# A change to a kernel

A Trainium2 kernel in raw Bass. Each change is traced through the code before it is run; then its result is given, and at the end why.

## The inputs

From the reference program:

~~~python
kernel_name = 'mk_audio_tower_d2_tok_audfeat256_r4_2e3963'
~~~

The reference program's inputs, by name, type and shape:

~~~text
x: float32 [128, 256, 64]
L0_tok_w: float32 [5, 1, 64]
L0_tok_b: float32 [64]
L0_tok_gamma: float32 [64]
L0_tok_beta: float32 [64]
L0_tok_alpha: float32 [64]
L0_attn_W: float32 [64, 64]
L0_ffn_Wq_pk: float32 [64, 512]
L0_ffn_pk_keys: float32 [2, 64, 8, 32]
L0_ffn_Wq: float32 [64, 512]
L0_ffn_keys_table: float32 [32768, 64]
L0_ffn_values_table: float32 [32768, 64]
L0_ffn_Wo: float32 [512, 64]
L1_attn_Wqkv: float32 [64, 192]
L1_attn_Wout: float32 [64, 64]
L1_attn_bout: float32 [64]
L1_attn_gamma: float32 [64]
L1_attn_beta: float32 [64]
L1_ffn_gamma: float32 [64]
L1_ffn_beta: float32 [64]
L1_ffn_Wr: float32 [64, 8]
L1_ffn_br: float32 [8]
L1_ffn_W1: float32 [8, 64, 128]
L1_ffn_b1: float32 [8, 128]
L1_ffn_W2: float32 [8, 128, 64]
L1_ffn_b2: float32 [8, 64]
~~~

## The kernel

This version passes the check below. Parts that the changes do not touch are left out, as marked.

~~~python
from collections import namedtuple
from contextlib import ExitStack
import numpy as np
import concourse.bass as bass
from concourse import mybir
F32 = mybir.dt.float32
F16 = mybir.dt.float16
BF16 = mybir.dt.bfloat16
U32 = mybir.dt.uint32
I32 = mybir.dt.int32
ALU = mybir.AluOpType
ACT = mybir.ActivationFunctionType
AX = mybir.AxisListType
B, T_IN, C = 128, 256, 64
TAPS, STRIDE = 5, 2
T = T_IN // STRIDE
PAIRS = B // 2
HEADS, SIDES, SUBKEYS, DKEY = 8, 2, 64, 32
GROUPS = SIDES * HEADS
TOPK = 16
KV = 2 * C
E, HID = 8, 128
L1_HEADS = 8
NEG = -3.0e38
FLOOR = -1000.0
CHOSEN = float(np.exp(16.5))
EPS_TOK, EPS = 1e-3, 1e-5
Q_SCALE = C ** -0.5
DENSE = 6
GATHERED = HEADS - DENSE
PICKS = GATHERED * TOPK
CHUNKS = SUBKEYS * SUBKEYS // 128
BEATS = DENSE * CHUNKS
HALF = SUBKEYS // 2
LAYOUTS = 4
MAP_OF = (1, 4, 3, 2)
PER_LAYOUT = CHUNKS // LAYOUTS
QUAD = 4
QUADS = BEATS // QUAD
TAB_RING = 4
EW_RING = 12
PS_RING = 3
MASK_AT = 1.5
LAG = 9
RING = 4
MOV_RING = 2 + DENSE % 2
HALF_TABLE = SUBKEYS * SUBKEYS // 2
SEGMENTS = []
# ... lines 49 to 53 left out
CAND = _off
CANDP = CAND + CAND % 4
ROWS = {}
# ... lines 57 to 62 left out
ROW_WORDS = _at
Pair = namedtuple("Pair", "n half par")
def spread(first, last, hops):
    hops = [(hop.split(":") + ["1"])[:2] for hop in hops.split()]
    shares = [float(share) for _, share in hops]
    return {name: first + (last - first) * sum(shares[:k]) / sum(shares[:-1]) for k, (name, _) in enumerate(hops)}
TAIL_END = LAG + 6
SELECT_AT = 6
UNITS_END = SELECT_AT + 0.4 * BEATS
SELECT_END = CHUNKS * (DENSE - 1) + 4
SELECT_US = 66.0
UNIT_US = 9.35
def at_select(us):
    if us < 4 * UNIT_US:
        return SELECT_AT + (UNITS_END - SELECT_AT) * us / (4 * UNIT_US)
    return UNITS_END + (SELECT_END - UNITS_END) * (us - 4 * UNIT_US) / (SELECT_US - 4 * UNIT_US)
def at_unit(u, us):
    return at_select(UNIT_US * u + us)
FRONT = spread(at_unit(3, 0) + 2, BEATS - 2,
               "xin_tr:3 x2t:3 conv:8 stats:6 mean:6 dev:20 var:16 root1:4 h0:8 root2:3 xh1:4 gram:2 gram_copy:2 "
               "attn_m:2 attn_m_copy:2 attn0:2 h1:4 root3:3 xh2:4 xh2_tr")
def at_prep(d, beat):
    return CHUNKS * ((d - 1) % DENSE) + LAG + beat
FILLS = ((0, 1), (1, 3), (3, 5))
FILL_AT = (0.25, 6.25, 8.25)
FIRST_FILL_AT = (5.25, 8.25, 10.25)
def at_fill(d, part):
    return at_prep(d, (FILL_AT if d > 0 else FIRST_FILL_AT)[part])
EARLY = {"queries": 1, "q_copy": 2.4}
BACK = spread(TAIL_END + 1, BEATS - 5,
# ... lines 93 to 96 left out
SUMS_AT = SELECT_END + 0.5
GATHER_AT = SUMS_AT + 7 - BEATS
GATHER_STEP = (BEATS - 28) / (2 * GATHERED * TOPK)
def mov_slot(d):
    return 2 if DENSE % 2 and d == DENSE - 1 else d % 2
def at_weigh(m, part):
    return at_gather(m + 1, 0) + 5 + 0.72 * TOPK * GATHER_STEP * part / 4
def at_gather(m, k):
    return GATHER_AT + GATHER_STEP * (TOPK * m + k)
def at_add(m):
    return SUMS_AT + 7.5 * m
def after_dense(d):
    ready = CHUNKS * (d + 1) + LAG
    return ready + 0.7, ready + 3.25
BANK_ORDER = [k for _, k in sorted([(after_dense(d)[1] % BEATS, ("dense", d)) for d in range(DENSE)]
                                   + [(at_fill(d, i), ("map", 3 * d + i))
                                      for d in range(DENSE) for i in range(3)])]
def bank_use(pair, kind, k):
    at = BANK_ORDER.index((kind, k))
    period = pair.n + (kind == "dense" and k == DENSE - 1) - (kind == "map" and k < 3)
    before = 2 + len(BANK_ORDER) * period + at
    if not isinstance(period, int):
        return before
    if period < 0:
        return k
    if period == 0:
        return before + (at <= BANK_ORDER.index(("dense", DENSE - 1)))
    if period == PAIRS - 1:
        return before - sum(BANK_ORDER.index(("map", i)) < at for i in range(3))
    return 2 + len(BANK_ORDER) * period - 3 if period == PAIRS else before
def interleave(*chains):
    due = [[next(chain, None), chain] for chain in chains]
    while True:
        left = [d for d in due if d[0] is not None]
        if not left:
            return
        nearest = min(left, key=lambda d: d[0])
        nearest[0] = next(nearest[1], None)
def over_pairs(eng, front, select, prep, tail, back, weigh, sums, dense):
    def period(own, before, ahead, later):
        chains = []
        if before is not None:
            chains.append(tail(before))
        if own is not None:
            chains.append(prep(own))
        if before is not None:
            chains.append(back(before))
        if ahead is not None:
            chains.append(select(ahead))
        if later is not None:
            chains.append(front(later))
        if own is not None:
            chains += [weigh(own), sums(own), dense(own)]
        interleave(*chains)
    def numbered(n):
        return Pair(n, n // 2, n % 2) if 0 <= n < PAIRS else None
    interleave(front(numbered(0)))
    interleave(select(numbered(0)), front(numbered(1)))
    period(numbered(0), None, numbered(1), numbered(2))
    with eng.Fori(0, (PAIRS - 4) // 4) as it:
        for q in range(4):
            period(*(Pair(4 * it + q + k, 2 * it + (q + k) // 2, (q + k) % 2) for k in (1, 0, 2, 3)))
    for n in range(PAIRS - 3, PAIRS + 1):
        period(numbered(n), numbered(n - 1), numbered(n + 1), numbered(n + 2))
def positive(value):
    return not isinstance(value, int) or value > 0
def build(nc, x, rows, conv_m, attn_w_src, wqpk_t, keys_t, wq, table, wo, wqkv, wout, wr, w1, b1_t, w2, dense_t, out):
    ctx = ExitStack()
    def sb(name, shape, dt=F32):
        return ctx.enter_context(nc.sbuf_tensor(name, shape, dt))
    def sem(name):
        return ctx.enter_context(nc.semaphore(name))
    def psum(name, shape):
        return ctx.enter_context(nc.psum_tensor(name, shape, F32))
# ... lines 171 to 184 left out
    eps_ln = sb("eps_ln", [T, 1])
    rank_sel = sb("rank_sel", [128, CHUNKS, 128], F16)
    piece_sel = sb("piece_sel", [128, PER_LAYOUT, 128], F16)
    conv_sb = sb("conv_sb", [128, 3, C])
    attn_w = sb("attn_w", [128, 128])
    score_w = sb("score_w", [128, GROUPS * SUBKEYS])
    wq_sb = sb("wq_sb", [128, HEADS * C])
# ... lines 192 to 198 left out
    def rc(name):
        a, b = ROWS[name]
        return row[:, a:b]
    def rc2(name):
        return rc(name)[:, None, :].to_broadcast([T, 2, C])
# ... lines 204 to 253 left out
    rank_hot = [sb(f"rank_hot{p}", [T, TOPK, SIDES, SUBKEYS], F16) for p in range(2)]
    mov = [sb(f"mov{d}", [128, 1 + LAYOUTS, 2 * T], F16) for d in range(MOV_RING)]
    tab = sb("tab", [128, TAB_RING, QUAD, KV])
    ew = sb("ew", [128, EW_RING, 4 * T])
    dense_t_sb = sb("dense_t_sb", [128, 2 * T])
    gath = sb("gath", [T, RING, TOPK, KV])
    wqpk_sb = gath[0:DKEY, 0, :, :]
# ... lines 261 to 307 left out
    y_e = attn_o[:, :, :, :].rearrange("t p a b -> t p (a b)").rearrange("t p (e c) -> t p e c", e=E)
    y_sum = z
    h_out = [sb(f"h_out{p}", [T, 2, C]) for p in range(2)]
    p_s = [psum(f"p_s{k}", [128, 512]) for k in range(PS_RING)]
    p_g = psum("p_g", [128, 512])
    p_d = psum("p_d", [128, 512])
    p_f = psum("p_f", [128, 512])
# ... lines 315 to 317 left out
    pool_ones = sem("pool_ones")
    pool_consts = sem("pool_consts")
# ... lines 320 to 352 left out
    bank_free = sem("bank_free")
    pieces_ready = sem("pieces_ready")
    ranks_ready = sem("ranks_ready")
    map_tr = sem("map_tr")
    tab_loaded = [sem(f"tab_loaded{k}") for k in range(TAB_RING)]
    pair_mm = sem("pair_mm")
    dense_e_ready = sem("dense_e_ready")
    dense_w_ready = sem("dense_w_ready")
    quad_done = sem("quad_done")
    dense_out_ready = sem("dense_out_ready")
    dense_tr = sem("dense_tr")
    q_mm = sem("q_mm")
# ... lines 365 to 404 left out
    out_done = [sem(f"out_done{p}") for p in range(2)]
    waits_passed = sem("waits_passed")
    N_CONST_DMAS = 14
    BUILT = 10
    POOL_CONSTS = 14
    def hold(eng, s, value):
        eng.wait_ge(s, value)
        eng.sem_inc(waits_passed, 1)
    x_pairs = x.rearrange("(n p) (t k) c -> n t p (k c)", p=2, k=2)
    out_pairs = out.rearrange("(n p) t c -> n t p c", p=2)
    def of_pair(pairs, n):
        return pairs[n] if isinstance(n, int) else pairs[bass.ds(n, 1)].rearrange("o t p j -> (o t) p j")
    block = ctx.enter_context(nc.Block())
    @block.sync
    def _(sp):
        for dst, src in ((row[:, :], rows), (attn_w[:, :], attn_w_src), (wqpk_sb, wqpk_t), (keys_sb, keys_t),
                         (conv_sb[:, :, :], conv_m), (wq_sb[:, :], wq), (wo_sb[:, :, :], wo),
                         (wqkv_sb[:, :, :], wqkv), (wout_sb[:, :, :], wout), (wr_sb[:, :], wr),
                         (w1_sb[:, :, :], w1)):
            sp.dma_start(dst, src).then_inc(consts_loaded, 16)
        def load(pair):
            if positive(pair.n - 1 if isinstance(pair.n, int) else pair.n):
                hold(sp, xin_tr, pair.n - 1)
            sp.dma_start(xin[pair.par][:, :, :], of_pair(x_pairs, pair.n)).then_inc(x_loaded[pair.par], 16)
        def tables(pair):
            for u in range(QUADS):
                d, q = divmod(u, CHUNKS // QUAD)
                free = QUADS * pair.n + u - TAB_RING + 1
                if positive(free):
                    hold(sp, quad_done, free)
                sp.dma_start(tab[:, u % TAB_RING, :, :], dense_t[d, :, QUAD * q:QUAD * q + QUAD, :]
                             ).then_inc(tab_loaded[u % TAB_RING], 16)
        def store(pair):
            hold(sp, out_ready, pair.n + 1)
            sp.dma_start(of_pair(out_pairs, pair.n), h_out[pair.par][:, :, :]).then_inc(out_done[pair.par], 16)
        load(Pair(0, 0, 0))
        load(Pair(1, 0, 1))
        load(Pair(2, 1, 0))
        tables(Pair(0, 0, 0))
        with sp.Fori(0, (PAIRS - 4) // 2) as it:
            for q in range(2):
                load(Pair(2 * it + q + 3, it + q + 1, 1 - q))
                tables(Pair(2 * it + q + 1, it + q, 1 - q))
                store(Pair(2 * it + q, it, q))
        load(Pair(PAIRS - 1, (PAIRS - 1) // 2, 1))
        for n in range(PAIRS - 3, PAIRS):
            tables(Pair(n, n // 2, n % 2))
            store(Pair(n - 1, (n - 1) // 2, (n - 1) % 2))
        store(Pair(PAIRS - 1, (PAIRS - 1) // 2, 1))
        for p in range(2):
            sp.wait_ge(out_done[p], 16 * (PAIRS // 2) + 16)
    @block.gpsimd
    def _(pool):
        G = nc.gpsimd
        G.memset(ident[:, :], 0.0).then_inc(pool_ones, 1)
        G.memset(causal[:, :], 0.0).then_inc(pool_ones, 1)
        G.memset(blocks[:, :], 1.0).then_inc(pool_ones, 1)
        G.memset(mean_w[:, :], 1.0 / 128).then_inc(pool_ones, 1)
        G.memset(x2t[:, :, :].rearrange("q p t -> q (p t)"), 0.0).then_inc(pool_ones, 1)
        G.memset(attn_m[:, :], 0.0).then_inc(pool_ones, 1)
        G.memset(cand_i[:, :, :].rearrange("t g c -> t (g c)"), 0.0).then_inc(pool_ones, 1)
        G.memset(eps_tok[:, :], EPS_TOK).then_inc(pool_ones, 1)
        G.memset(rank_sel[:, :, :].rearrange("k c m -> k (c m)"), 1.0).then_inc(pool_ones, 1)
        G.memset(piece_sel[:, :, :].rearrange("k c m -> k (c m)"), 1.0).then_inc(pool_ones, 1)
        pool.wait_ge(pool_ones, BUILT)
        G.affine_select(out=ident[:, :], in_=ident[:, :], pattern=[[-1, 128]], compare_op=ALU.not_equal,
                        fill=1.0, base=0, channel_multiplier=1).then_inc(pool_consts, 1)
        G.affine_select(out=causal[:, :], in_=causal[:, :], pattern=[[-1, T]], compare_op=ALU.is_ge,
                        fill=NEG, base=0, channel_multiplier=1).then_inc(pool_consts, 1)
        b8 = blocks[:, :].rearrange("r (g j) -> r g j", g=2 * L1_HEADS)
        G.affine_select(out=b8, in_=b8, pattern=[[-8, 2 * L1_HEADS], [0, 8]], compare_op=ALU.is_ge,
                        fill=0.0, base=0, channel_multiplier=1).then_inc(pool_consts, 1)
        pool.wait_ge(pool_consts, 3)
        G.affine_select(out=b8, in_=b8, pattern=[[8, 2 * L1_HEADS], [0, 8]], compare_op=ALU.is_ge,
                        fill=0.0, base=7, channel_multiplier=-1).then_inc(pool_consts, 1)
        G.iota(iota_k[:, :], pattern=[[1, SUBKEYS]], base=0, channel_multiplier=0,
               allow_small_or_imprecise_dtypes=True).then_inc(pool_consts, 1)
        G.iota(iota_c[:, :], pattern=[[1, CANDP]], base=0, channel_multiplier=0,
               allow_small_or_imprecise_dtypes=True).then_inc(pool_consts, 1)
        G.iota(iota_e[:, :], pattern=[[1, E]], base=0, channel_multiplier=0,
               allow_small_or_imprecise_dtypes=True).then_inc(pool_consts, 1)
        G.iota(table_base[:, :], pattern=[[2 * HALF_TABLE, GATHERED]], base=HALF_TABLE, channel_multiplier=0,
               allow_small_or_imprecise_dtypes=True).then_inc(pool_consts, 1)
        G.iota(rank_left[:, :], pattern=[[-1, TOPK]], base=TOPK, channel_multiplier=0,
               allow_small_or_imprecise_dtypes=True).then_inc(pool_consts, 1)
        G.memset(eps_ln[:, :], EPS).then_inc(pool_consts, 1)
        pool.wait_ge(pool_consts, 10)
        G.tensor_copy(ident_bf[:, :], ident[:, :]).then_inc(pool_consts, 1)
        G.tensor_copy(ident_h[:, :], ident[:, :]).then_inc(pool_consts, 1)
        b4 = blocks[:, :].rearrange("r (p g j) -> r p g j", p=2, g=L1_HEADS)
        G.tensor_tensor(head_of[:, :], b4[:, 0, :, 0], b4[:, 1, :, 0], ALU.add).then_inc(pool_ones, 1)
        pool.wait_ge(pool_consts, 12)
        pool.wait_ge(pool_ones, BUILT + 1)
        for h1 in range(2):
            for h0 in range(2):
                first = PER_LAYOUT * (2 * h1 + h0)
                side0 = rank_sel[0:SUBKEYS, first:first + PER_LAYOUT, :].rearrange("k c (l i) -> k (c l) i", i=HALF)
                G.affine_select(out=side0, in_=side0, pattern=[[0, HALF], [-1, HALF]], compare_op=ALU.is_equal,
                                fill=0.0, base=-HALF * h0, channel_multiplier=1).then_inc(pool_ones, 1)
        pool.wait_ge(pool_ones, BUILT + 5)
        for h1 in range(2):
            for h0 in range(2):
                first = PER_LAYOUT * (2 * h1 + h0)
                side1 = rank_sel[SUBKEYS:128, first:first + PER_LAYOUT, :].rearrange("k c (l i) -> k (c l) i", i=HALF)
                G.affine_select(out=side1, in_=side1, pattern=[[-1, HALF], [0, HALF]], compare_op=ALU.is_equal,
                                fill=0.0, base=-HALF * h1, channel_multiplier=1).then_inc(pool_ones, 1)
        pool.wait_ge(pool_ones, BUILT + 9)
        for part in range(4):
            rows_of = piece_sel[HALF * part:HALF * part + HALF, :, :].rearrange("k c (l i) -> k (c l) i", i=HALF)
            G.affine_select(out=rows_of, in_=rows_of, pattern=[[-(part // 2), HALF], [part // 2 - 1, HALF]],
                            compare_op=ALU.is_equal, fill=0.0, base=0, channel_multiplier=1).then_inc(pool_ones, 1)
            pool.wait_ge(pool_ones, BUILT + 10 + part)
        pool.wait_ge(consts_loaded, 16 * N_CONST_DMAS)
        G.affine_select(out=attn_w[:, :], in_=attn_w[:, :], pattern=[[1, 128]], compare_op=ALU.is_gt,
                        fill=0.0, base=0, channel_multiplier=-1).then_inc(pool_consts, 1)
        pool.sem_inc(pool_consts, 1)
        def gather(pair):
            for m in range(2 * GATHERED):
                p, h = divmod(m, GATHERED)
                if h == 0:
                    yield at_gather(m, 0) - 0.2
                    hold(pool, idx_ready, 2 * pair.n + p + 1)
                if positive(2 * GATHERED * pair.n + m - RING + 1):
                    yield at_gather(m, 0) - 0.1
                    hold(pool, summed, 2 * GATHERED * pair.n + m - RING + 1)
                slot = (2 * GATHERED * pair.par + m) % RING
                for k in range(TOPK):
                    yield at_gather(m, k)
                    at = TOPK * h + k
                    beat = BEATS * pair.n + int(at_gather(m, k))
                    if not isinstance(beat, int) or beat > 0:
                        hold(pool, pair_mm, beat)
                    G.indirect_dma_start(
                        out=gath[:, slot, k, :], out_offset=None, in_=table[:, :],
                        in_offset=bass.IndirectOffsetOnAxis(ap=idx[pair.par][:, p, at:at + 1], axis=0),
                    ).then_inc(gathered[pair.par][m], 16)
        def add_up(pair, m):
            p, h = divmod(m, GATHERED)
            slot = (2 * GATHERED * pair.par + m) % RING
            head = 2 * GATHERED * pair.n + m
            hold(pool, scaled, head + 1)
            for i, half in enumerate((8, 4, 2)):
                if i > 0:
                    hold(pool, halved, 3 * head + i)
                G.tensor_tensor(gath[:, slot, 0:half, :], gath[:, slot, 0:half, :], gath[:, slot, half:2 * half, :],
                                ALU.add).then_inc(halved, 1)
            hold(pool, halved, 3 * head + 3)
            G.tensor_tensor(kv[pair.par][:, p, :, h, :], gath[:, slot, 0, :].rearrange("t (s c) -> t s c", s=2),
                            gath[:, slot, 1, :].rearrange("t (s c) -> t s c", s=2), ALU.add).then_inc(summed, 1)
        def sums(pair):
            for m in range(2 * GATHERED):
                yield at_add(m) - BEATS
                beat = BEATS * pair.n + int(at_add(m))
                hold(pool, pair_mm, beat)
                add_up(pair, m)
        interleave(gather(Pair(0, 0, 0)))
        with pool.Fori(0, PAIRS // 2 - 1) as it:
# ... lines 562 to 564 left out
        last = Pair(PAIRS - 1, (PAIRS - 1) // 2, 1)
# ... lines 566 to 568 left out
    def _(dve):
        V = nc.vector
        V_sync = dve.drain
        def newton(var, eps, r0, tmp, dst):
            V.scalar_tensor_tensor(tmp[:, 0, :], var, eps, r0[:, :], ALU.add, ALU.mult)
            V_sync()
            V.scalar_tensor_tensor(tmp[:, 1, :], tmp[:, 0, :], -0.5, r0[:, :], ALU.mult, ALU.mult)
            V_sync()
            V.scalar_tensor_tensor(dst[:, :], tmp[:, 1, :], 1.5, r0[:, :], ALU.add, ALU.mult)
            V_sync()
        def stats(src, stats6, mv, ready):
            for p in range(2):
                V.bn_stats(stats6[:, p, :], src[:, p, :])
            V_sync()
            for p in range(2):
                last = V.bn_aggr(mv[:, p, :], stats6[:, p, :])
            last.then_inc(ready, 1)
            V_sync()
        def normalise(dst, src, mv, rstd):
            for p in range(2):
                last = V.tensor_scalar(dst[:, p, :], src[:, p, :], mv[:, p, 0:1], rstd[:, p:p + 1],
                                       ALU.subtract, ALU.mult)
            return last
# ... lines 592 to 798 left out
        def prepare(pair, d):
            hots = [rank_hot[p][:, :, :, :].rearrange("t r s (c i) -> t r s c i", i=2) for p in range(2)]
            for p in range(2):
                yield at_fill(d, 0) + 2 * p - 10.2
                if p == 0 and positive(3 * DENSE * pair.n + 3 * d - 2):
                    dve.wait_ge(map_tr, 3 * DENSE * pair.n + 3 * d - 2)
                shape = [T, TOPK * SIDES, SUBKEYS // 2, 2]
                V.tensor_tensor(hots[p].rearrange("t r s c i -> t (r s) c i"),
                                iota_k[:, :].rearrange("t (c i) -> t c i", i=2)[:, None, :, :].to_broadcast(shape),
                                rank_key[:, DENSE * p + d, :, :, :].rearrange("t r s i -> t (r s) i")[:, :, None, :]
                                .to_broadcast(shape), ALU.is_equal)
            V_sync()
            for p in range(2):
                yield at_fill(d, 0) + p - 6.2
                V.tensor_tensor(hots[p][:, :, 0, :, :], hots[p][:, :, 0, :, :],
                                rank_val[:, DENSE * p + d, :, None, :].to_broadcast([T, TOPK, SUBKEYS // 2, 2]),
                                ALU.mult).then_inc(ranks_ready, 1)
        def prep(pair):
            for d in range(1, DENSE):
                yield from prepare(pair, d)
        def mask(pair, c):
            dve.wait_ge(dense_e_ready, BEATS * pair.n + c + 1)
            four = ew[:, (c - 3) % EW_RING:(c - 3) % EW_RING + 4, :]
            V.scalar_tensor_tensor(four[:, :, 2 * T:4 * T], four[:, :, 0:2 * T], CHOSEN, four[:, :, 2 * T:4 * T],
                                   ALU.is_gt, ALU.mult).then_inc(dense_w_ready, 1)
        def dense(pair):
            for c in range(3, BEATS, 4):
                if c + MASK_AT < BEATS:
                    yield c + MASK_AT
                    mask(pair, c)
        def tail(pair):
            for c in range(3, BEATS, 4):
                if c + MASK_AT >= BEATS:
                    yield c + MASK_AT - BEATS
                    mask(pair, c)
        def nothing(pair):
            return iter(())
        def back(pair):
            done = pair.n
            count = pair.n + 1
            def attention(p):
# ... lines 840 to 849 left out
                V.tensor_tensor(attn_o[:, p, :, :].rearrange("t a b -> t (a b)").rearrange("t (h d) -> t h d", h=HEADS),
                                px[:, p, :].rearrange("t (h d) -> t h d", h=HEADS),
                                row_inv[:, :, None].to_broadcast([T, HEADS, C]), ALU.mult).then_inc(attn_o_ready, 1)
            yield from attention(0)
            yield from attention(1)
# ... lines 855 to 961 left out
        dve.wait_ge(consts_loaded, 16 * N_CONST_DMAS)
        dve.wait_ge(pool_consts, POOL_CONSTS)
        dve.sem_inc(y_taken, 1)
        V.reciprocal(rank_inv[:, :], rank_left[:, :])
        V_sync()
        over_pairs(dve, front, select, prep, tail, back, nothing, nothing, dense)
    @block.scalar
    def _(act):
        A = nc.scalar
# ... lines 971 to 975 left out
        A.preload_act_table_set("natural_log_exp_and_others")
        act.wait_ge(pool_consts, POOL_CONSTS)
        for r in range(TOPK):
            A.activation(ident_rank[:, r, :], ident[:, :], ACT.Copy, scale=float(TOPK - r))
# ... lines 980 to 982 left out
        last.then_inc(score_ready, 1)
        def root(var, log, rstd0, ready, bias, scale=1.0):
            A.activation(log[:, :], var, ACT.Ln, bias=bias[:, 0:1], scale=scale)
            act.drain()
            A.activation(rstd0[:, :], log[:, :], ACT.Exp, scale=-0.5).then_inc(ready, 1)
# ... lines 988 to 1008 left out
        def select(pair):
            count = pair.n + 1
            yield EARLY["q_copy"] + 0.8
            act.wait_ge(xh2_tr, count)
            A.copy(xh2_t[pair.par][:, :], p_f[:, 0:128]).then_inc(xh2_t_ready, 1)
            for u in range(4):
                yield at_unit(u, 0) - (0.8 if u == 0 else 2.4)
                act.wait_ge(sim_mm, 4 * pair.n + u + 1)
                A.copy(sim[:, u, :, :].rearrange("t h k -> t (h k)"), p_f[:, :]).then_inc(sim_ready, 1)
            yield at_select(48.5)
            act.wait_ge(fin_d_ready, count)
            A.activation(fin_e[:, :, :], fin_d[:, :, :], ACT.Exp).then_inc(fin_e_ready, 1)
            yield max(at_select(49.0), BACK["root1"] + 1)
            A.copy(h1[pair.par][:, :, :], h1_new[:, :, :]).then_inc(h1_kept, 1)
            yield from prepare(pair, 0)
        def prepare(pair, d):
            for part, (first, last) in enumerate(FILLS):
                yield at_fill(d, part) + (2.15 if part == 0 else 1.15)
                act.wait_ge(map_tr, 3 * DENSE * pair.n + 3 * d + part + 1)
                A.copy(mov[mov_slot(d)][:, first:last, :].rearrange("q a t -> q (a t)"),
                       p_g[:, 0:2 * T * (last - first)]).then_inc(bank_free, 1)
        def prep(pair):
            for d in range(1, DENSE):
                yield from prepare(pair, d)
        def exponent(pair, c):
            act.wait_ge(pair_mm, BEATS * pair.n + c + 1)
            A.activation(ew[:, c % EW_RING, :], p_s[c % PS_RING][:, :], ACT.Exp).then_inc(dense_e_ready, 1)
        def empty(pair, d):
            act.wait_ge(quad_done, QUADS * pair.n + CHUNKS // QUAD * (d + 1))
            A.copy(dense_t_sb[:, :], p_d[:, 0:2 * T]).then_inc(dense_out_ready, 1)
        def keep_dense(pair, d):
            act.wait_ge(dense_tr, DENSE * pair.n + d + 1)
            for p in range(2):
                g = HEADS * p + GATHERED + d
                last = A.activation(kv[pair.par][:, p, :, GATHERED + d, :],
                                    p_g[:, 128 * p:128 * p + 128].rearrange("t (s c) -> t s c", s=2), ACT.Copy,
                                    scale=fin_r[pair.par][:, g:g + 1])
            last.then_inc(bank_free, 1)
        def dense(pair):
            for c in range(BEATS - 1):
                if c > LAG and (c - LAG) % CHUNKS == 0:
                    yield after_dense((c - LAG) // CHUNKS - 1)[0]
                    empty(pair, (c - LAG) // CHUNKS - 1)
                yield c + 1
                exponent(pair, c)
        def tail(pair):
            yield 0
            exponent(pair, BEATS - 1)
            yield after_dense(DENSE - 1)[0] - BEATS
            empty(pair, DENSE - 1)
            yield after_dense(DENSE - 1)[1] + 1.15 - BEATS
            keep_dense(pair, DENSE - 1)
# ... lines 1061 to 1074 left out
        def sums(pair):
            for kind, k in BANK_ORDER:
                if kind == "dense" and k < DENSE - 1:
                    yield after_dense(k)[1] + 1.15
                    keep_dense(pair, k)
# ... lines 1080 to 1154 left out
    def _(pe):
        M = nc.tensor.matmul
        TR = nc.tensor.transpose
# ... lines 1158 to 1164 left out
        def lanes(p):
            return slice(C * p, C * p + C)
# ... lines 1167 to 1216 left out
        def prepare(pair, d):
            def fill(part):
                use = bank_use(pair, "map", 3 * d + part)
                if positive(use):
                    hold(pe, bank_free, use)
            for p in range(2):
                yield at_fill(d, 0) + p
                if p == 0:
                    fill(0)
                hold(pe, ranks_ready, 2 * DENSE * pair.n + 2 * d + p + 1)
                for r in range(TOPK):
                    last = M(p_g[:, T * p:T * p + T], rank_hot[p][:, r, :, :].rearrange("t s i -> t (s i)"),
                             ident_rank[:, r, :], start=(r == 0), stop=(r == TOPK - 1))
            last.then_inc(map_tr, 1)
            yield at_fill(d, 1)
            if d == 0:
                hold(pe, pieces_ready, pair.n + 1)
            fill(1)
            for half in range(2):
                for p in range(2):
                    at = 2 * T * half + T * p
                    last = M(p_g[:, at:at + T], pieces[pair.par][:, p, d, half, :, :, :].rearrange("t s w i -> t (s w i)"),
                             ident_h[:, :], start=True, stop=True)
            last.then_inc(map_tr, 1)
            yield at_fill(d, 2)
            fill(2)
            for half in range(2):
                for p in range(2):
                    at = 2 * T * half + T * p
                    for s in range(SIDES):
                        last = M(p_g[64 * s:64 * s + 64, at:at + T],
                                 pieces[pair.par][:, p, d, (half + s) % 2, s, :, :].rearrange("t w i -> t (w i)"),
                                 ident_h[:, :], start=True, stop=True)
            last.then_inc(map_tr, 1)
        def prep(pair):
            for d in range(1, DENSE):
                yield from prepare(pair, d)
        def pair_sums(pair, c):
            d = c // CHUNKS
            if c % CHUNKS == 0:
                hold(pe, bank_free, bank_use(pair, "map", 3 * d + 2) + 1)
            last_user = c - PS_RING if c >= PS_RING else max(k for k in range(BEATS) if k % PS_RING == c) - BEATS
            if positive(BEATS * pair.n + last_user + 1):
                hold(pe, dense_e_ready, BEATS * pair.n + last_user + 1)
            bank = p_s[c % PS_RING]
            layout, k = divmod(c % CHUNKS, PER_LAYOUT)
            M(bank[:, 0:2 * T], rank_sel[:, c % CHUNKS, :], mov[mov_slot(d)][:, 0, :], start=True, stop=True)
            M(bank[:, 2 * T:4 * T], piece_sel[:, k, :], mov[mov_slot(d)][:, MAP_OF[layout], :], start=True, stop=True
              ).then_inc(pair_mm, 1)
        def product(pair, c):
            d, k = divmod(c, CHUNKS)
            u, i = divmod(c, QUAD)
            hold(pe, dense_w_ready, BEATS // 4 * pair.n + c // 4 + 1)
            if i == 0:
                hold(pe, tab_loaded[u % TAB_RING], 16 * (QUADS // TAB_RING) * pair.n + 16 * (u // TAB_RING) + 16)
            if k == 0 and positive(DENSE * pair.n + d):
                hold(pe, dense_out_ready, DENSE * pair.n + d)
            last = M(p_d[:, 0:2 * T], tab[:, u % TAB_RING, i, :], ew[:, c % EW_RING, 2 * T:4 * T],
                     start=(k == 0), stop=(k == CHUNKS - 1))
            if i == QUAD - 1:
                last.then_inc(quad_done, 1)
        def cross(pair, d):
            hold(pe, dense_out_ready, DENSE * pair.n + d + 1)
            hold(pe, bank_free, bank_use(pair, "dense", d))
            for p in range(2):
                last = TR(p_g[:, 128 * p:128 * p + 128], dense_t_sb[:, T * p:T * p + T], ident[:, :])
            last.then_inc(dense_tr, 1)
        def dense(pair):
            for c in range(BEATS):
                yield c
                pair_sums(pair, c)
                yield c + 0.5
                if c >= LAG:
                    product(pair, c - LAG)
        def tail(pair):
            for c in range(BEATS - LAG, BEATS):
                yield c + LAG - BEATS + 0.5
                product(pair, c)
            yield after_dense(DENSE - 1)[1] - BEATS
            cross(pair, DENSE - 1)
        def sums(pair):
            for kind, k in BANK_ORDER:
                if kind == "dense" and k < DENSE - 1:
                    yield after_dense(k)[1]
                    cross(pair, k)
        def back(pair):
            done = pair.n
            count = pair.n + 1
# ... lines 1305 to 1414 left out
        def nothing(pair):
            return iter(())
        over_pairs(pe, front, select, prep, tail, back, nothing, sums, dense)
    ctx.close()
def kernel(**inputs):
# ... lines 1420 to 1428 left out
    def twice(a):
        return np.concatenate([a, a], axis=0)
    def diagonal(a):
        z = np.zeros((2 * a.shape[0], 2 * a.shape[1]), np.float32)
        z[:a.shape[0], :a.shape[1]] = a
        z[a.shape[0]:, a.shape[1]:] = a
        return z
# ... lines 1436 to 1443 left out
    arrays = {
# ... lines 1445 to 1454 left out
        "wout": np.tile(g["L1_attn_Wout"].reshape(-1, C // L1_HEADS, C).transpose(1, 0, 2), (2 * L1_HEADS, 1, 1)),
# ... lines 1456 to 1464 left out
    args = [nc.dram_tensor(f"in_{k}", v.shape, F32, kind="ExternalInput").ap() for k, v in arrays.items()]
    out = nc.dram_tensor("out", (B, T, C), F32, kind="ExternalOutput").ap()
# ... lines 1467 to 1470 left out
~~~

## The check

Each version is built for the chip and then run in the instruction-level simulator with its race detector on. The run must end, and the outputs must be finite and agree with the reference within bounds. A version can fail by a data race, a semaphore race, a deadlock, NaN or inf, wrong values, a read of memory that it has not written, or a refusal by the build. The simulator fills memory that was never written with NaN and refuses most reads of bytes that still belong to an earlier tile.

## Change 1, to the kernel above

~~~diff
--- before.py
+++ after.py
@@ -23,7 +23,8 @@
 L1_HEADS = 8
 NEG = -3.0e38
 FLOOR = -1000.0
-CHOSEN = float(np.exp(16.5))
+STEEP = 256.0
+RANK_OFFSET = -16.5
 EPS_TOK, EPS = 1e-3, 1e-5
 Q_SCALE = C ** -0.5
 DENSE = 6
@@ -38,10 +39,11 @@
 QUAD = 4
 QUADS = BEATS // QUAD
 TAB_RING = 4
-EW_RING = 12
-PS_RING = 3
-MASK_AT = 1.5
+EW_RING = 16
 LAG = 9
+RANKS_X_AT, EXPONENTS_AT, RANKS_AT, EXPONENTS_X_AT = 0.4, 1.4, 2.2, 2.8
+PENALTY_AT, EXP_AT, EXP_X_AT, MASK_AT = 1.0, 2.0, 3.4, 3.2
+PRODUCT_AT = 0.9
 RING = 4
 MOV_RING = 2 + DENSE % 2
 HALF_TABLE = SUBKEYS * SUBKEYS // 2
@@ -185,6 +187,7 @@
     eps_ln = sb("eps_ln", [T, 1])
     rank_sel = sb("rank_sel", [128, CHUNKS, 128], F16)
     piece_sel = sb("piece_sel", [128, PER_LAYOUT, 128], F16)
+    rank_off = sb("rank_off", [128, 1])
     conv_sb = sb("conv_sb", [128, 3, C])
     attn_w = sb("attn_w", [128, 128])
     score_w = sb("score_w", [128, GROUPS * SUBKEYS])
@@ -254,7 +257,7 @@
     rank_hot = [sb(f"rank_hot{p}", [T, TOPK, SIDES, SUBKEYS], F16) for p in range(2)]
     mov = [sb(f"mov{d}", [128, 1 + LAYOUTS, 2 * T], F16) for d in range(MOV_RING)]
     tab = sb("tab", [128, TAB_RING, QUAD, KV])
-    ew = sb("ew", [128, EW_RING, 4 * T])
+    ew = sb("ew", [128, EW_RING, 2 * T])
     dense_t_sb = sb("dense_t_sb", [128, 2 * T])
     gath = sb("gath", [T, RING, TOPK, KV])
     wqpk_sb = gath[0:DKEY, 0, :, :]
@@ -308,7 +311,8 @@
     y_e = attn_o[:, :, :, :].rearrange("t p a b -> t p (a b)").rearrange("t p (e c) -> t p e c", e=E)
     y_sum = z
     h_out = [sb(f"h_out{p}", [T, 2, C]) for p in range(2)]
-    p_s = [psum(f"p_s{k}", [128, 512]) for k in range(PS_RING)]
+    p_s = [psum(f"p_s{k}", [128, 512]) for k in range(2)]
+    p_r = psum("p_r", [128, 512])
     p_g = psum("p_g", [128, 512])
     p_d = psum("p_d", [128, 512])
     p_f = psum("p_f", [128, 512])
@@ -355,10 +359,15 @@
     ranks_ready = sem("ranks_ready")
     map_tr = sem("map_tr")
     tab_loaded = [sem(f"tab_loaded{k}") for k in range(TAB_RING)]
-    pair_mm = sem("pair_mm")
-    dense_e_ready = sem("dense_e_ready")
-    dense_w_ready = sem("dense_w_ready")
-    quad_done = sem("quad_done")
+    ranks_x_mm = sem("ranks_x_mm")
+    penalty_ready = sem("penalty_ready")
+    exponents_x_mm = sem("exponents_x_mm")
+    weights_x_ready = sem("weights_x_ready")
+    exponents_mm = sem("exponents_mm")
+    exp_ready = sem("exp_ready")
+    ranks_mm = sem("ranks_mm")
+    weights_ready = sem("weights_ready")
+    product_done = sem("product_done")
     dense_out_ready = sem("dense_out_ready")
     dense_tr = sem("dense_tr")
     q_mm = sem("q_mm")
@@ -405,8 +414,8 @@
     out_done = [sem(f"out_done{p}") for p in range(2)]
     waits_passed = sem("waits_passed")
     N_CONST_DMAS = 14
-    BUILT = 10
-    POOL_CONSTS = 14
+    BUILT = 12
+    POOL_CONSTS = 15
     def hold(eng, s, value):
         eng.wait_ge(s, value)
         eng.sem_inc(waits_passed, 1)
@@ -431,7 +440,7 @@
                 d, q = divmod(u, CHUNKS // QUAD)
                 free = QUADS * pair.n + u - TAB_RING + 1
                 if positive(free):
-                    hold(sp, quad_done, free)
+                    hold(sp, product_done, QUAD * free)
                 sp.dma_start(tab[:, u % TAB_RING, :, :], dense_t[d, :, QUAD * q:QUAD * q + QUAD, :]
                              ).then_inc(tab_loaded[u % TAB_RING], 16)
         def store(pair):
@@ -465,16 +474,21 @@
         G.memset(cand_i[:, :, :].rearrange("t g c -> t (g c)"), 0.0).then_inc(pool_ones, 1)
         G.memset(eps_tok[:, :], EPS_TOK).then_inc(pool_ones, 1)
         G.memset(rank_sel[:, :, :].rearrange("k c m -> k (c m)"), 1.0).then_inc(pool_ones, 1)
-        G.memset(piece_sel[:, :, :].rearrange("k c m -> k (c m)"), 1.0).then_inc(pool_ones, 1)
+        signed = piece_sel[:, :, :].rearrange("k (b s i) m -> k b s (i m)", s=2, i=2)
+        G.memset(signed[:, :, 0, :], 1.0).then_inc(pool_ones, 1)
+        G.memset(signed[:, :, 1, :], -1.0).then_inc(pool_ones, 1)
+        G.memset(rank_off[:, :], RANK_OFFSET).then_inc(pool_ones, 1)
         pool.wait_ge(pool_ones, BUILT)
         G.affine_select(out=ident[:, :], in_=ident[:, :], pattern=[[-1, 128]], compare_op=ALU.not_equal,
                         fill=1.0, base=0, channel_multiplier=1).then_inc(pool_consts, 1)
         G.affine_select(out=causal[:, :], in_=causal[:, :], pattern=[[-1, T]], compare_op=ALU.is_ge,
                         fill=NEG, base=0, channel_multiplier=1).then_inc(pool_consts, 1)
+        G.affine_select(out=rank_off[:, :], in_=rank_off[:, :], pattern=[[0, 1]], compare_op=ALU.is_ge,
+                        fill=0.0, base=-SUBKEYS, channel_multiplier=1).then_inc(pool_consts, 1)
         b8 = blocks[:, :].rearrange("r (g j) -> r g j", g=2 * L1_HEADS)
         G.affine_select(out=b8, in_=b8, pattern=[[-8, 2 * L1_HEADS], [0, 8]], compare_op=ALU.is_ge,
                         fill=0.0, base=0, channel_multiplier=1).then_inc(pool_consts, 1)
-        pool.wait_ge(pool_consts, 3)
+        pool.wait_ge(pool_consts, 4)
         G.affine_select(out=b8, in_=b8, pattern=[[8, 2 * L1_HEADS], [0, 8]], compare_op=ALU.is_ge,
                         fill=0.0, base=7, channel_multiplier=-1).then_inc(pool_consts, 1)
         G.iota(iota_k[:, :], pattern=[[1, SUBKEYS]], base=0, channel_multiplier=0,
@@ -488,12 +502,12 @@
         G.iota(rank_left[:, :], pattern=[[-1, TOPK]], base=TOPK, channel_multiplier=0,
                allow_small_or_imprecise_dtypes=True).then_inc(pool_consts, 1)
         G.memset(eps_ln[:, :], EPS).then_inc(pool_consts, 1)
-        pool.wait_ge(pool_consts, 10)
+        pool.wait_ge(pool_consts, 11)
         G.tensor_copy(ident_bf[:, :], ident[:, :]).then_inc(pool_consts, 1)
         G.tensor_copy(ident_h[:, :], ident[:, :]).then_inc(pool_consts, 1)
         b4 = blocks[:, :].rearrange("r (p g j) -> r p g j", p=2, g=L1_HEADS)
         G.tensor_tensor(head_of[:, :], b4[:, 0, :, 0], b4[:, 1, :, 0], ALU.add).then_inc(pool_ones, 1)
-        pool.wait_ge(pool_consts, 12)
+        pool.wait_ge(pool_consts, 13)
         pool.wait_ge(pool_ones, BUILT + 1)
         for h1 in range(2):
             for h0 in range(2):
@@ -531,9 +545,9 @@
                 for k in range(TOPK):
                     yield at_gather(m, k)
                     at = TOPK * h + k
-                    beat = BEATS * pair.n + int(at_gather(m, k))
+                    beat = BEATS * pair.n + int(at_gather(m, k)) - LAG
                     if not isinstance(beat, int) or beat > 0:
-                        hold(pool, pair_mm, beat)
+                        hold(pool, product_done, beat)
                     G.indirect_dma_start(
                         out=gath[:, slot, k, :], out_offset=None, in_=table[:, :],
                         in_offset=bass.IndirectOffsetOnAxis(ap=idx[pair.par][:, p, at:at + 1], axis=0),
@@ -554,8 +568,8 @@
         def sums(pair):
             for m in range(2 * GATHERED):
                 yield at_add(m) - BEATS
-                beat = BEATS * pair.n + int(at_add(m))
-                hold(pool, pair_mm, beat)
+                beat = BEATS * pair.n + int(at_add(m)) - LAG
+                hold(pool, product_done, beat)
                 add_up(pair, m)
         interleave(gather(Pair(0, 0, 0)))
         with pool.Fori(0, PAIRS // 2 - 1) as it:
@@ -816,21 +830,16 @@
         def prep(pair):
             for d in range(1, DENSE):
                 yield from prepare(pair, d)
-        def mask(pair, c):
-            dve.wait_ge(dense_e_ready, BEATS * pair.n + c + 1)
-            four = ew[:, (c - 3) % EW_RING:(c - 3) % EW_RING + 4, :]
-            V.scalar_tensor_tensor(four[:, :, 2 * T:4 * T], four[:, :, 0:2 * T], CHOSEN, four[:, :, 2 * T:4 * T],
-                                   ALU.is_gt, ALU.mult).then_inc(dense_w_ready, 1)
+        def mask(pair, g):
+            dve.wait_ge(exp_ready, QUADS * pair.n + g + 1)
+            dve.wait_ge(ranks_mm, QUADS * pair.n + g + 1)
+            slot = QUAD * g % EW_RING
+            two = ew[:, slot:slot + 2, :].rearrange("m c t -> m (c t)")
+            V.scalar_tensor_tensor(two, p_r[:, :], 0.0, two, ALU.is_gt, ALU.mult).then_inc(weights_ready, 1)
         def dense(pair):
-            for c in range(3, BEATS, 4):
-                if c + MASK_AT < BEATS:
-                    yield c + MASK_AT
-                    mask(pair, c)
-        def tail(pair):
-            for c in range(3, BEATS, 4):
-                if c + MASK_AT >= BEATS:
-                    yield c + MASK_AT - BEATS
-                    mask(pair, c)
+            for g in range(QUADS):
+                yield QUAD * g + MASK_AT
+                mask(pair, g)
         def nothing(pair):
             return iter(())
         def back(pair):
@@ -964,7 +973,7 @@
         dve.sem_inc(y_taken, 1)
         V.reciprocal(rank_inv[:, :], rank_left[:, :])
         V_sync()
-        over_pairs(dve, front, select, prep, tail, back, nothing, nothing, dense)
+        over_pairs(dve, front, select, prep, nothing, back, nothing, nothing, dense)
     @block.scalar
     def _(act):
         A = nc.scalar
@@ -1025,16 +1034,30 @@
             for part, (first, last) in enumerate(FILLS):
                 yield at_fill(d, part) + (2.15 if part == 0 else 1.15)
                 act.wait_ge(map_tr, 3 * DENSE * pair.n + 3 * d + part + 1)
-                A.copy(mov[mov_slot(d)][:, first:last, :].rearrange("q a t -> q (a t)"),
-                       p_g[:, 0:2 * T * (last - first)]).then_inc(bank_free, 1)
+                into = mov[mov_slot(d)][:, first:last, :].rearrange("q a t -> q (a t)")
+                if part == 0:
+                    A.activation(into, p_g[:, 0:2 * T], ACT.Identity, bias=rank_off[:, 0:1]).then_inc(bank_free, 1)
+                else:
+                    A.copy(into, p_g[:, 0:2 * T * (last - first)]).then_inc(bank_free, 1)
         def prep(pair):
             for d in range(1, DENSE):
                 yield from prepare(pair, d)
-        def exponent(pair, c):
-            act.wait_ge(pair_mm, BEATS * pair.n + c + 1)
-            A.activation(ew[:, c % EW_RING, :], p_s[c % PS_RING][:, :], ACT.Exp).then_inc(dense_e_ready, 1)
+        def penalty(pair, g):
+            bank = p_s[g % 2]
+            act.wait_ge(ranks_x_mm, QUADS * pair.n + g + 1)
+            A.activation(bank[:, :], bank[:, :], ACT.Relu, scale=-STEEP).then_inc(penalty_ready, 1)
+        def exponent(pair, g):
+            slot = QUAD * g % EW_RING
+            act.wait_ge(exponents_mm, QUADS * pair.n + g + 1)
+            A.activation(ew[:, slot:slot + 2, :].rearrange("m c t -> m (c t)"), p_s[(g + 1) % 2][:, :], ACT.Exp
+                         ).then_inc(exp_ready, 1)
+        def exponent_x(pair, g):
+            slot = QUAD * g % EW_RING + 2
+            act.wait_ge(exponents_x_mm, QUADS * pair.n + g + 1)
+            A.activation(ew[:, slot:slot + 2, :].rearrange("m c t -> m (c t)"), p_s[g % 2][:, :], ACT.Exp, scale=-1.0
+                         ).then_inc(weights_x_ready, 1)
         def empty(pair, d):
-            act.wait_ge(quad_done, QUADS * pair.n + CHUNKS // QUAD * (d + 1))
+            act.wait_ge(product_done, BEATS * pair.n + CHUNKS * (d + 1))
             A.copy(dense_t_sb[:, :], p_d[:, 0:2 * T]).then_inc(dense_out_ready, 1)
         def keep_dense(pair, d):
             act.wait_ge(dense_tr, DENSE * pair.n + d + 1)
@@ -1045,15 +1068,18 @@
                                     scale=fin_r[pair.par][:, g:g + 1])
             last.then_inc(bank_free, 1)
         def dense(pair):
-            for c in range(BEATS - 1):
-                if c > LAG and (c - LAG) % CHUNKS == 0:
-                    yield after_dense((c - LAG) // CHUNKS - 1)[0]
-                    empty(pair, (c - LAG) // CHUNKS - 1)
-                yield c + 1
-                exponent(pair, c)
+            for g in range(QUADS):
+                yield QUAD * g + PENALTY_AT
+                penalty(pair, g)
+                if g > LAG // QUAD and (g - LAG // QUAD) % (CHUNKS // QUAD) == 0:
+                    d = (g - LAG // QUAD) // (CHUNKS // QUAD) - 1
+                    yield after_dense(d)[0]
+                    empty(pair, d)
+                yield QUAD * g + EXP_AT
+                exponent(pair, g)
+                yield QUAD * g + EXP_X_AT
+                exponent_x(pair, g)
         def tail(pair):
-            yield 0
-            exponent(pair, BEATS - 1)
             yield after_dense(DENSE - 1)[0] - BEATS
             empty(pair, DENSE - 1)
             yield after_dense(DENSE - 1)[1] + 1.15 - BEATS
@@ -1251,30 +1277,53 @@
         def prep(pair):
             for d in range(1, DENSE):
                 yield from prepare(pair, d)
-        def pair_sums(pair, c):
-            d = c // CHUNKS
-            if c % CHUNKS == 0:
-                hold(pe, bank_free, bank_use(pair, "map", 3 * d + 2) + 1)
-            last_user = c - PS_RING if c >= PS_RING else max(k for k in range(BEATS) if k % PS_RING == c) - BEATS
-            if positive(BEATS * pair.n + last_user + 1):
-                hold(pe, dense_e_ready, BEATS * pair.n + last_user + 1)
-            bank = p_s[c % PS_RING]
-            layout, k = divmod(c % CHUNKS, PER_LAYOUT)
-            M(bank[:, 0:2 * T], rank_sel[:, c % CHUNKS, :], mov[mov_slot(d)][:, 0, :], start=True, stop=True)
-            M(bank[:, 2 * T:4 * T], piece_sel[:, k, :], mov[mov_slot(d)][:, MAP_OF[layout], :], start=True, stop=True
-              ).then_inc(pair_mm, 1)
+        def ranks_x(pair, g):
+            if g % (CHUNKS // QUAD) == 0:
+                hold(pe, bank_free, bank_use(pair, "map", 3 * (g // (CHUNKS // QUAD)) + 2) + 1)
+            if positive(QUADS * pair.n + g):
+                hold(pe, exp_ready, QUADS * pair.n + g)
+            d, k = divmod(QUAD * g, CHUNKS)
+            for i in range(2):
+                last = M(p_s[g % 2][:, 2 * T * i:2 * T * i + 2 * T], rank_sel[:, k + 2 + i, :], mov[mov_slot(d)][:, 0, :],
+                         start=(i == 0), stop=False, skip_group_check=True)
+            last.then_inc(ranks_x_mm, 1)
+        def exponents_x(pair, g):
+            d, k = divmod(QUAD * g, CHUNKS)
+            layout, k = divmod(k, PER_LAYOUT)
+            hold(pe, penalty_ready, QUADS * pair.n + g + 1)
+            for i in range(2):
+                last = M(p_s[g % 2][:, 2 * T * i:2 * T * i + 2 * T], piece_sel[:, k + 2 + i, :],
+                         mov[mov_slot(d)][:, MAP_OF[layout], :], start=False, stop=True, skip_group_check=True)
+            last.then_inc(exponents_x_mm, 1)
+        def exponents(pair, g):
+            if positive(QUADS * pair.n + g):
+                hold(pe, weights_x_ready, QUADS * pair.n + g)
+            d, k = divmod(QUAD * g, CHUNKS)
+            layout, k = divmod(k, PER_LAYOUT)
+            for i in range(2):
+                last = M(p_s[(g + 1) % 2][:, 2 * T * i:2 * T * i + 2 * T], piece_sel[:, k + i, :],
+                         mov[mov_slot(d)][:, MAP_OF[layout], :], start=True, stop=True)
+            last.then_inc(exponents_mm, 1)
+        def ranks(pair, g):
+            if positive(QUADS * pair.n + g):
+                hold(pe, weights_ready, QUADS * pair.n + g)
+            d, k = divmod(QUAD * g, CHUNKS)
+            for i in range(2):
+                last = M(p_r[:, 2 * T * i:2 * T * i + 2 * T], rank_sel[:, k + i, :], mov[mov_slot(d)][:, 0, :],
+                         start=True, stop=True)
+            last.then_inc(ranks_mm, 1)
         def product(pair, c):
             d, k = divmod(c, CHUNKS)
             u, i = divmod(c, QUAD)
-            hold(pe, dense_w_ready, BEATS // 4 * pair.n + c // 4 + 1)
             if i == 0:
+                hold(pe, weights_ready, QUADS * pair.n + u + 1)
                 hold(pe, tab_loaded[u % TAB_RING], 16 * (QUADS // TAB_RING) * pair.n + 16 * (u // TAB_RING) + 16)
+            if i == 2:
+                hold(pe, weights_x_ready, QUADS * pair.n + u + 1)
             if k == 0 and positive(DENSE * pair.n + d):
                 hold(pe, dense_out_ready, DENSE * pair.n + d)
-            last = M(p_d[:, 0:2 * T], tab[:, u % TAB_RING, i, :], ew[:, c % EW_RING, 2 * T:4 * T],
-                     start=(k == 0), stop=(k == CHUNKS - 1))
-            if i == QUAD - 1:
-                last.then_inc(quad_done, 1)
+            M(p_d[:, 0:2 * T], tab[:, u % TAB_RING, i, :], ew[:, c % EW_RING, :], start=(k == 0),
+              stop=(k == CHUNKS - 1)).then_inc(product_done, 1)
         def cross(pair, d):
             hold(pe, dense_out_ready, DENSE * pair.n + d + 1)
             hold(pe, bank_free, bank_use(pair, "dense", d))
@@ -1282,15 +1331,31 @@
                 last = TR(p_g[:, 128 * p:128 * p + 128], dense_t_sb[:, T * p:T * p + T], ident[:, :])
             last.then_inc(dense_tr, 1)
         def dense(pair):
-            for c in range(BEATS):
-                yield c
-                pair_sums(pair, c)
-                yield c + 0.5
+            for g in range(QUADS):
+                c = QUAD * g
+                yield c + RANKS_X_AT
+                ranks_x(pair, g)
+                yield c + PRODUCT_AT
                 if c >= LAG:
                     product(pair, c - LAG)
+                yield c + EXPONENTS_AT
+                exponents(pair, g)
+                yield c + 1 + PRODUCT_AT
+                if c + 1 >= LAG:
+                    product(pair, c + 1 - LAG)
+                yield c + RANKS_AT
+                ranks(pair, g)
+                yield c + EXPONENTS_X_AT
+                exponents_x(pair, g)
+                yield c + 2 + PRODUCT_AT
+                if c + 2 >= LAG:
+                    product(pair, c + 2 - LAG)
+                yield c + 3 + PRODUCT_AT
+                if c + 3 >= LAG:
+                    product(pair, c + 3 - LAG)
         def tail(pair):
             for c in range(BEATS - LAG, BEATS):
-                yield c + LAG - BEATS + 0.5
+                yield c + LAG - BEATS + PRODUCT_AT
                 product(pair, c)
             yield after_dense(DENSE - 1)[1] - BEATS
             cross(pair, DENSE - 1)
~~~

### Trace

1. The hunks, in order.
- `CHOSEN` goes; `STEEP` = 256 and `RANK_OFFSET` = -16.5 come in; `EW_RING` 12 to 16; new time constants.
- New SBUF `rank_off` [128,1]; `ew` becomes [128,16,256].
- PSUM: `p_s` drops to two banks, `p_r` is added; the bank count is unchanged.
- Four semaphores go, nine come; `BUILT` 12, `POOL_CONSTS` 15.
- SP `tables` waits on `product_done`, `QUAD * free`.
- Pool: signed memsets of `piece_sel`, memset and select of `rank_off`, waits 4, 11, 13; `gather` and `sums` pace on `product_done`.
- DVE `mask` reads `p_r` and two `ew` slots; its `tail` goes.
- ACT: biased Identity fill, `penalty`, `exponent`, `exponent_x`, `empty`, new `dense`.
- PE: `ranks_x`, `exponents_x`, `exponents`, `ranks`, `product`, new `dense`.

2. Pool counts. `pool_ones`: 8 memsets, `rank_sel`, two `signed`, `rank_off` make 12. `pool_consts`: four selects (4), one more select, five iotas and `eps_ln` (11), two copies (13), `attn_w` and `sem_inc` (15). All agree. `signed` splits 8 as b=2, s=2, i=2: chunks 0,1,4,5 are +1, chunks 2,3,6,7 are -1. ACT reads `rank_off` after `act.wait_ge(pool_consts, POOL_CONSTS)`.

3. Values. BEATS = 192, QUADS = 48. `base=-SUBKEYS` with `is_ge` keeps -16.5 on partitions 64 to 127 only. Each `rank_sel` column picks one row of side 0 and one of side 1, so the sum is rank - 16.5, matching the old `> exp(16.5)` test as `p_r > 0`. On the x path, Relu(-256·(rank - 16.5)) is 0 or at least 128; `exponents_x` uses chunks `k + 2 + i` with k in {0,4}, the negative ones; `Exp` with scale -1 gives exp(e - penalty), finite and negligible when not chosen. The arithmetic is consistent.

4. Does `exponents_x` add onto what ACT wrote? The Trainium skill, PSUM — Partial Sum Buffer, states that a first matmul clears the written-bits of the whole bank, that ScalarE writes leave them alone, and that a later matmul without the flag adds where the bit is set. `ranks_x(g)`: i=0 clears bank g%2 and sets columns 0-255; i=1 (`start=False`) finds its bits clear, overwrites and sets 256-511. Between it and `exponents_x(g)` the printed `start=True` matmuls target `p_s[(g+1)%2]`, `p_r`, `p_d` or `p_g`. The bits stay set, so both halves accumulate onto the penalty.

5. Bank hand-offs on `p_s`. Bank 0 for g=0,1,2: `ranks_x(0)`, `penalty(0)`, `exponents_x(0)`, `exponent_x(0)`, `exponents(1)`, `exponent(1)`, `ranks_x(2)`. The waits in turn: `ranks_x_mm` 1, `penalty_ready` 1, `exponents_x_mm` 1, `weights_x_ready` 1, `exponents_mm` 2, `exp_ready` 2. Bank 1 begins with `exponents(0)`, and `ranks_x(1)` holds `exp_ready` 1. At the wrap, `exponent(47)` reads bank 0 and the next pair's `ranks_x(0)` holds `exp_ready` 48(n+1). `p_r`: `mask(g)` waits `ranks_mm` g+1, `ranks(g+1)` holds `weights_ready` g+1. Each link has its semaphore.

6. The `ew` ring. `exponent(g)` writes slots 4g%16 and the next; the earlier readers are `product(4(g-4))` and `product(4(g-4)+1)`, issued at beats 4g-6.1 and 4g-5.1, before `exponents(g)` at 4g+1.4. The same page states that matmuls start and complete in program order, so `exponents_mm` g+1 covers them. `exponent_x(g)` likewise follows products issued at 4g-4.1 and 4g-3.1. `mask(g-4)` wrote those slots, and `product` held `weights_ready` for it. For g=0 of a later pair the readers are products 176 to 179, issued at beats 185.9 to 188.9 of the earlier period. Reads: `product` holds `weights_ready` u+1 at i=0 and `weights_x_ready` u+1 at i=2. `mask` has one PSUM tensor input and slot at most 12.

7. `mov` reuse. Fill of d overwrites slot d%2, last read by PE for d-2 up to beat 32(d-1)-1.2; the map matmul for d sits at 32(d-1)+9.25 and ACT waits `map_tr`. First reads follow `hold(pe, bank_free, ...)` in `ranks_x`, the first PE call of such a quad. Ordered both ways.

8. Table ring. `tables` for u waits `product_done` 4(u-3): products up to 4u-13, the last reader of quad u-4. For u=4 that is 4, products 0 to 3. 192 increments per pair match `empty`'s `BEATS * pair.n + CHUNKS * (d + 1)`.

9. Can ACT's `empty` block? It runs at g = 10, 18, 26, 34, 42 for d = 0 to 4, at beat 41.7 for d=0, between `penalty(10)` at 41 and `exponent(10)` at 42. It needs 32 products; product 31 is issued at 40.9, needing quad 7's weights and table. PE's `exponents(10)` at 41.4 needs `weights_x_ready` 10, raised at 39.4. Product 32 at 41.9 holds `dense_out_ready` 1, raised by `empty(0)`. No cycle. In the tail, product 191 is at 8.9 and `empty(5)` at 9.7, before product 0 at 9.9.

10. Times within a quad: ACT 1.0, 2.0, 3.4 wait on PE 0.4, 1.4, 2.8; PE 2.8 waits ACT 1.0; DVE 3.2 waits ACT 2.0 and PE 2.2; the next quad's PE 4.4, 5.4, 6.2 wait ACT 2.0, ACT 3.4, DVE 3.2. Every producer has an earlier time than its consumer, so the merged queues close no loop.

11. Pool pacing. SELECT_END = 164, SUMS_AT = 164.5, GATHER_AT = -20.5, GATHER_STEP = 164/64 = 2.5625. A hold at nominal beat b now needs b-9 products; the last, index b-10, is issued at b-0.1. Formerly `pair_mm` b was reached at about b-1, so the pacing moves by under a beat. `sums`: `at_add(m)` = 164.5, 172, 179.5, 187 give counts 155, 163, 170, 178, all inside the pair. Negative offsets reach 192n-29, products of the previous pair at about beat 172, after `idx_ready`; offsets up to -0 reach tail products at up to 8.9 of the next period. `product`'s own holds wait only on ACT, DVE and SP. Whether those engines, or PE ahead of a product in its queue, wait on a Pool result within that one beat lies in `weigh` and `back`, partly left out.

12. Removed waits. `dense_e_ready` guarded bank reuse and `mask`, now `exp_ready` and `weights_x_ready`; `dense_w_ready` became the two holds in `product`; `quad_done` became `product_done`. Did DVE `tail` carry anything else? Only the last `mask`, which now runs at 191.2 inside `dense`. Uses of the old names in left-out lines cannot be seen; the diff shows none altered. The Trainium skill does not say how `skip_group_check` is treated.

13. Weighing. No printed wait is short, no count disagrees, and no cycle forms. The riskiest new access is `exponents_x` accumulating with `start=False` onto ACT's in-place Relu; `hold(pe, penalty_ready, QUADS * pair.n + g + 1)` orders it, and `start=(i == 0)` in `ranks_x` leaves all 512 columns' bits set. The remaining risk is a check on the split group. The version should pass.

Verdict before the run: it passes the check (chance of passing: 77 in 100).

### Result

The version passed the check. It also gave the right result on a Trainium2 chip.

## Why change 1 passed

A near version failed with a data race:

~~~text
RaceCondition: Serialization hazard (Pool instruction with Q7 core 4 writing SBUF partitions 64-79 then Pool instruction with Q7 core 0 writing SBUF partitions 64-79): the earlier instruction is Pool instruction #15 and engine Pool is only synchronized with Pool instructions through #4 when the current instruction issues; two Q7 cores both reading, or both writing, the same 16 SBUF partitions at the same time can corrupt data and hang the Pool engine (seen on trn2 hardware). Make the Pool engine wait for the earlier instruction's completion before it issues the current one.
Earlier instruction:
[cut]
~~~

From that version to this one (the hunks that bear on the fault; 2 others are left out):

~~~diff
--- before.py
+++ after.py
@@ -478,6 +478,5 @@
         G.memset(signed[:, :, 0, :], 1.0).then_inc(pool_ones, 1)
         G.memset(signed[:, :, 1, :], -1.0).then_inc(pool_ones, 1)
-        G.memset(rank_off[0:SUBKEYS, :], 0.0).then_inc(pool_ones, 1)
-        G.memset(rank_off[SUBKEYS:128, :], RANK_OFFSET).then_inc(pool_ones, 1)
+        G.memset(rank_off[:, :], RANK_OFFSET).then_inc(pool_ones, 1)
         pool.wait_ge(pool_ones, BUILT)
         G.affine_select(out=ident[:, :], in_=ident[:, :], pattern=[[-1, 128]], compare_op=ALU.not_equal,
@@ -485,8 +484,10 @@
         G.affine_select(out=causal[:, :], in_=causal[:, :], pattern=[[-1, T]], compare_op=ALU.is_ge,
                         fill=NEG, base=0, channel_multiplier=1).then_inc(pool_consts, 1)
+        G.affine_select(out=rank_off[:, :], in_=rank_off[:, :], pattern=[[0, 1]], compare_op=ALU.is_ge,
+                        fill=0.0, base=-SUBKEYS, channel_multiplier=1).then_inc(pool_consts, 1)
         b8 = blocks[:, :].rearrange("r (g j) -> r g j", g=2 * L1_HEADS)
         G.affine_select(out=b8, in_=b8, pattern=[[-8, 2 * L1_HEADS], [0, 8]], compare_op=ALU.is_ge,
                         fill=0.0, base=0, channel_multiplier=1).then_inc(pool_consts, 1)
-        pool.wait_ge(pool_consts, 3)
+        pool.wait_ge(pool_consts, 4)
         G.affine_select(out=b8, in_=b8, pattern=[[8, 2 * L1_HEADS], [0, 8]], compare_op=ALU.is_ge,
                         fill=0.0, base=7, channel_multiplier=-1).then_inc(pool_consts, 1)
~~~

The near version built `rank_off` with two memsets, the second being `G.memset(rank_off[SUBKEYS:128, :], RANK_OFFSET)`. It starts at partition 64 and has no wait before it. The message has Q7 core 4 writing partitions 64-79, then core 0 writing them. Pool is synchronized only through #4, which puts the pair before the first Pool wait, where this memset is the only printed write that starts at partition 64. The earlier instruction is likely a 128-partition memset, such as one on `signed`.

The rule comes from the message: two cores must not write the same 16 partitions without a completion wait, and no memset before it shares its bytes.

The passing version writes `G.memset(rank_off[:, :], RANK_OFFSET)` over all 128 partitions, so each core keeps its own rows. After `pool.wait_ge(pool_ones, BUILT)`, a full-width `affine_select` with `base=-SUBKEYS` zeroes partitions 0-63.

Offset writes also stand in the passing kernel, with waits. `side1` on `rank_sel[SUBKEYS:128, ...]` follows `pool.wait_ge(pool_ones, BUILT + 5)`, and each `rows_of` select is followed by its own wait.

The other fragile place, `exponents_x` adding onto ACT's Relu, is held by `hold(pe, penalty_ready, ...)` and `start=(i == 0)`. The near version on a chip: not run.

The trace in hindsight. One detail is false: step 11 says that offsets up to -0 reach tail products. Offset 0 needs 192n-9 products, the last being index 182, issued at 191.9 inside `dense`; offsets 1 to 9 reach the tail products, issued at 0.9 to 8.9. The verdict does not rest on it. Steps 4 and 5 decided the forecast: the written-bits stay set, and each bank hand-off has its semaphore.

Step 2 counted the Pool semaphores but never asked which partitions the new `rank_off` writes start at, the risk the near version shows.

Left-out lines carry several points: step 3's integer ranks, step 4's further `start=True` targets (the PE writes behind ACT's reads of `p_f` are not printed), step 11's order after `idx_ready`, and step 12's old names.

The pass settles that the build accepts `skip_group_check`, that the new Pool pacing does not deadlock, and that no stale semaphore name stops the build. The chip result supports accumulation onto ScalarE-written PSUM for these inputs.

To carry over. When a change adds a GpSimd write to a tile slice that starts above partition 0, check that a completion wait or an explicit drain separates it from neighbouring Pool instructions in which another Q7 core writes those partitions, even in other tensors. A full-width memset, a wait and a full-width `affine_select` passed here where the sliced memset did not.
